# A change to a kernel

A Trainium2 kernel in raw Bass. Each change is traced through the code before it is run; then its result is given, and at the end why.

## The inputs

The reference program's inputs, by name, type and shape:

~~~text
x: float32 [12500, 256]
src: int32 [200000]
dst: int32 [200000]
edge_weight: float32 [200000]
L0_gnn_W: float32 [256, 256]
L0_gnn_b: float32 [256]
L0_gnn_W1: float32 [256, 256]
L0_gnn_b1: float32 [256]
L0_gnn_W2: float32 [256, 256]
L0_gnn_b2: float32 [256]
L0_mix_w_qkv: float32 [256, 768]
L0_mix_b_qkv: float32 [768]
L0_mix_kln_g: float32 [32]
L0_mix_kln_b: float32 [32]
L0_mix_vln_g: float32 [32]
L0_mix_vln_b: float32 [32]
L0_mix_w1: float32 [256, 256]
L0_mix_b1: float32 [256]
L0_mix_w2: float32 [256, 256]
L0_mix_b2: float32 [256]
L0_ffn_gamma: float32 [256]
L0_ffn_beta: float32 [256]
L0_ffn_Wr: float32 [256, 8]
L0_ffn_br: float32 [8]
L0_ffn_W1: float32 [8, 256, 512]
L0_ffn_b1: float32 [8, 512]
L0_ffn_W2: float32 [8, 512, 256]
L0_ffn_b2: float32 [8, 256]
~~~

## The kernel

This version passes the check below. Parts that the changes do not touch are left out, as marked.

~~~python
from contextlib import ExitStack
import concourse.bass as bass
from concourse import mybir
P = 128
N_NODES, D, N_EDGES = 12500, 256, 200000
HEADS, HEADC = 8, 32
N_EXPERTS, HIDDEN = 8, 512
EPS = 1e-5
DC = D // P
HC = HIDDEN // P
BLOCKS = -(-N_NODES // P)
assert BLOCKS % 2 == 0
NODES = BLOCKS * P
PAIRS = BLOCKS // 2
EDGE_COLS = BLOCKS * 16
assert EDGE_COLS * P >= N_EDGES
STEP_TILES = 16
STEPS = 104
TILES = STEPS * STEP_TILES
TILES_USED = N_EDGES // P + BLOCKS
assert TILES >= TILES_USED
FIRST_PAIR = 56
assert all(STEP_TILES * min(FIRST_PAIR + i, STEPS) * BLOCKS >= 2 * (i + 1) * TILES_USED for i in range(PAIRS))
DST_BITS = 14
SPARE = 6
assert ((1 << DST_BITS) - NODES) % (SPARE * P) == 0 and NODES < 1 << DST_BITS and SPARE * D <= TILES
GRANULE_BITS = 3
# ... lines 28 to 34 stand in the diff
PIECES = 6
SAME = 8192.0
GROUP_MASK = 7 << GRANULE_BITS
assert GROUPS_OUT <= 8
NOWHERE = 1 << 17
RANK_COLS = 512 // BLOCKS
RANK_BANKS = -(-LOT // RANK_COLS)
assert LOTS * LOT == EDGE_COLS and LOTS % 4 == 0 and GROUPS_OUT * GRANULE * P < SAME and SLOTS_OUT % 2 == 0
assert PIECES * SLOTS_OUT <= 512 and RANK_BANKS <= 6 and TILES * P < GRANULE * NOWHERE // 2 and LOTS <= P // 2
assert NODES <= 1 << DST_BITS
BANKS_BY_ACT = 3
SIDES = 2
SIDE = LOT // SIDES
assert SIDE * SIDES == LOT
RING = 4
BIAS_PIECES = 3
# ... lines 51 to 55 left out
PARTS = (70, 28)
# ... lines 57 to 60 left out
GROUPS = len(PARTS) * N_EXPERTS
# ... lines 62 to 76 left out
TAIL = 4
BACK_CHUNKS, TAIL_CHUNKS = PARTS[0] // BACK, PARTS[1] // TAIL
assert BACK_CHUNKS * BACK == PARTS[0] and TAIL_CHUNKS * TAIL == PARTS[1] and BACK_CHUNKS % 2 == 0
F32, I32, BF16 = mybir.dt.float32, mybir.dt.int32, mybir.dt.bfloat16
# ... lines 81 to 83 left out
def start_after(eng, sem, count):
    if not isinstance(count, int) or count > 0:
        eng.wait_ge(sem, count)
class Shared:
    pass
def gps_layer(nc, A, out):
    with ExitStack() as whole:
# ... lines 91 to 93 left out
        def sem(name):
            k.sems.append(nc.alloc_semaphore(name=name))
            return k.sems[-1]
# ... lines 97 to 100 left out
        k.sem, k.phase_done = sem, phase_done
        k.sb = lambda name, shape, dt=F32, ctx=whole: ctx.enter_context(nc.sbuf_tensor(name, shape, dt))
        k.ps = lambda name, shape, ctx: ctx.enter_context(nc.psum_tensor(name, shape, F32))
# ... lines 104 to 108 left out
        k.place_dram = nc.dram_tensor("place_dram", [2, LOTS, BLOCKS], BF16).ap()
# ... lines 110 to 175 left out
def sort_phases(k, ctx):
# ... lines 177 to 179 left out
    def lent(columns, dt=F32):
        s.taken += columns
        assert s.taken <= BLOCKS * D
        return room[:, s.taken - columns:s.taken].bitcast(dt)
    s.lent = lent
    s.block2 = lent(EDGE_COLS, BF16).rearrange("p (n two) -> p n two", two=2)
    s.pieces = lent(PIECES * EDGE_COLS // 2, BF16).rearrange("p (v n) -> p v n", v=PIECES)
    s.counts = lent(LOTS * BLOCKS // 2, BF16).rearrange("p (k b) -> p k b", b=BLOCKS)
    s.before = lent(LOT * P // 2, BF16).rearrange("p (c e) -> p c e", e=P)
    s.same = lent(LOT * BLOCKS, BF16).rearrange("p (u c b) -> p u c b", u=2, b=BLOCKS)
    s.step_diff = lent(LOTS * 4 // 2, BF16).rearrange("p (k j) -> p k j", j=4)
    s.not_yet = lent(LOTS)
    s.granule = lent(GROUPS_OUT * P)
# ... lines 193 to 198 stand in the diff
    sort_edges(k, s)
    k.phase_done()
def same_block(dve, s, buf, lot):
    return dve.tensor_tensor(
        s.same[:, buf, :, :].rearrange("p c (b two) -> p c b two", two=2),
        s.iota_b[:, 0:BLOCKS].rearrange("p (b two) -> p b two", two=2).unsqueeze(1).to_broadcast([P, LOT, BLOCKS // 2, 2]),
        s.block2[:, bass.ds(lot * LOT, LOT), :].unsqueeze(2).to_broadcast([P, LOT, BLOCKS // 2, 2]), ALU.is_equal)
def setup(k, s):
    nc, A = k.nc, k.A
    with ExitStack() as ctx:
        sb = lambda name, shape, dt=F32: k.sb(name, shape, dt, ctx)
        lent = s.lent
        s.taken = s.scratch_from
        src, dst, block_i, tmp_i = (lent(EDGE_COLS, I32) for _ in range(4))
        ew = lent(EDGE_COLS)
# ... lines 214 to 228 left out
        granule_i = sb("granule_i", [P, GROUPS_OUT * P], I32)
        granule_col_i = sb("granule_col_i", [P, GROUPS_OUT], I32)
        row_i = sb("row_i", [P, 1], I32)
# ... lines 232 to 239 stand in the diff
        ahead_i = sb("ahead_i", [P, LOTS], I32)
        odd_i = sb("odd_i", [P, LOTS], I32)
        quarter_i = sb("quarter_i", [P, LOTS], I32)
# ... lines 243 to 249 left out
        tiles_v = sb("tiles_v", [P, 2])
# ... lines 251 to 276 left out
        ps_cnt = [k.ps(f"ps_cnt{r}", [P, 512], ctx) for r in range(4)]
        psW = k.ps("psW", [P, 2, 512], ctx)
        psO = k.ps("psO", [P, 512], ctx)
        psC = k.ps("psC", [P, 512], ctx)
# ... lines 281 to 296 stand in the diff
        with nc.Block() as block:
            @block.sync
            def _(sp):
                sp.dma_start(src, A["src"]).then_inc(src_in, 16)
# ... lines 301 to 312 left out
                for at in (*range(0, FIRST_FIELD, SPARE), *range(FIRST_FIELD + BLOCKS, ROW_STEP, SPARE)):
                    sp.dma_start(padded[:, at:at + SPARE, :], spare).then_inc(zeroed, 16)
                for at in range(NODES, 1 << DST_BITS, SPARE * P):
                    sp.dma_start(k.table[at:at + SPARE * P, :].rearrange("(t p) d -> p t d", p=P), spare).then_inc(zeroed, 16)
                sp.wait_ge(rows_cast, 1)
# ... lines 318 to 325 stand in the diff
                sp.dma_start(k.places[:, :], k.places_dram.rearrange("(o b) t -> o (b t)", o=1)).then_inc(places_in, 16)
                sp.wait_ge(places_in, 16)
                sp.wait_ge(place_in, 16)
                sp.wait_ge(zeroed, 144 + 16 * len(range(NODES, 1 << DST_BITS, SPARE * P)))
            @block.scalar
            def _(act):
                with nc.allow_non_contiguous_dma(reason="columns of a few hundred words"):
# ... lines 333 to 342 left out
                                          v.rearrange("(e o) -> e o", o=1)).then_inc(small_in, 16)
                    for c in range(DC):
                        for h in range(HEADS_PER_CHUNK):
# ... lines 346 to 357 stand in the diff
                act.wait_ge(folded, 1)
                act.activation(k.gcn_w[:, :, :], psO[:, :].rearrange("p (c n) -> p c n", c=DC),
                               ACT.Copy).then_inc(fold_copied, 1)
                act.wait_ge(turned_done, 1)
                act.activation(place_rows[:, :, :],
                               ps_cnt[3][0:LOTS, 0:2 * P].rearrange("p (j b) -> p j b", j=2)[:, :, 0:BLOCKS],
                               ACT.Copy).then_inc(rows_cast, 1)
            @block.gpsimd
            def _(pool):
                pool.iota(iota_i[:, :], pattern=[[1, P]], base=0, channel_multiplier=0).then_inc(iota_made, 1)
                pool.iota(step_tile_i[:, :], pattern=[[1, STEP_TILES]], base=0,
                          channel_multiplier=STEP_TILES).then_inc(iota_made, 1)
                pool.iota(row_i[:, :], pattern=[[0, 1]], base=-2, channel_multiplier=1).then_inc(iota_made, 1)
# ... lines 371 to 376 stand in the diff
                pool.memset(tri[:, :], 1.0).then_inc(consts_made, 1)
                pool.memset(differ[:, :], 0.0).then_inc(consts_made, 1)
# ... lines 379 to 381 left out
                pool.affine_select(out=k.ident[:, :], in_=k.ident[:, :], compare_op=ALU.not_equal, fill=1.0,
                                   base=0, pattern=[[-1, P]], channel_multiplier=1).then_inc(diag_made, 1)
                pool.affine_select(out=tri[:, :], in_=tri[:, :], compare_op=ALU.is_gt, fill=0.0,
                                   base=0, pattern=[[1, P]], channel_multiplier=-1).then_inc(diag_made, 1)
                pool.affine_select(out=k.valid[:, :], in_=k.valid[:, :], compare_op=ALU.is_ge, fill=0.0,
                                   base=N_NODES - 1, pattern=[[-P, BLOCKS]],
                                   channel_multiplier=-1).then_inc(diag_made, 1)
                pool.affine_select(out=differ[:, :], in_=differ[:, :], compare_op=ALU.not_equal, fill=1.0,
                                   base=0, pattern=[[-1, P]], channel_multiplier=1).then_inc(diag_made, 1)
# ... lines 391 to 415 stand in the diff
                dve.tensor_copy(s.granule_col, granule_col_i[:, :]).then_inc(const_cast, 1)
                dve.tensor_copy(row[:, :], row_i[:, :]).then_inc(const_cast, 1)
# ... lines 418 to 430 stand in the diff
                dve.tensor_scalar(tmp_i, src, P - 1, 14, ALU.bitwise_and, ALU.logical_shift_left).then_inc(piece_done, 1)
                dve.wait_ge(piece_done, 1)
                dve.tensor_copy(s.pieces[:, 0, :], tmp_i).then_inc(piece_done, 1)
                dve.tensor_scalar(block_i, dst, (P - 1) << 7, None, ALU.bitwise_and).then_inc(piece_done, 1)
                dve.wait_ge(piece_done, 3)
                dve.tensor_copy(s.pieces[:, 1, :], block_i).then_inc(piece_done, 1)
                dve.tensor_scalar(tmp_i, dst, P - 1, None, ALU.bitwise_and).then_inc(piece_done, 1)
                dve.wait_ge(piece_done, 5)
                dve.tensor_copy(s.pieces[:, 2, :], tmp_i).then_inc(piece_done, 1)
# ... lines 440 to 447 stand in the diff
                dve.tensor_tensor(ahead[:, :], upto[:, :], total[:, :], ALU.subtract).then_inc(offs, 1)
                dve.tensor_scalar(edges_i[:, :], upto[:, LOTS - 1:LOTS], float(P - 1), None, ALU.add).then_inc(offs, 1)
                dve.wait_ge(offs, 4)
                dve.tensor_copy(ahead_i[:, :], ahead[:, :]).then_inc(offs, 1)
                dve.tensor_scalar(tiles_i[:, :], edges_i[:, :], 7, None, ALU.arith_shift_right).then_inc(offs, 1)
                dve.wait_ge(offs, 6)
                dve.tensor_scalar(odd_i[:, :], ahead_i[:, :], GRANULE - 1, None, ALU.bitwise_and).then_inc(offs, 1)
                dve.tensor_scalar(quarter_i[:, :], ahead_i[:, :], GRANULE_BITS, None, ALU.arith_shift_right).then_inc(offs, 1)
                dve.tensor_scalar(tiles[:, :], tiles_i[:, :], 1.0, None, ALU.max).then_inc(offs, 1)
                dve.wait_ge(offs, 9)
                dve.tensor_tensor(run_i[:, :], odd_i[:, :], total[:, :], ALU.add).then_inc(offs, 1)
                dve.tensor_scalar(tiles_v[:, 0:1], tiles[:, :], is_block[:, :], None, ALU.mult).then_inc(offs, 1)
                dve.scalar_tensor_tensor(out=key_part[:, :], in0=nowhere[:, :], scalar=2048.0 / NOWHERE, in1=tiles[:, :],
                                         op0=ALU.mult, op1=ALU.add).then_inc(rank_step, 1)
                dve.wait_ge(rank_step, 2)
                dve.scalar_tensor_tensor(out=key[:, :], in0=key_part[:, :], scalar=float(P), in1=row[:, :],
                                         op0=ALU.mult, op1=ALU.add).then_inc(rank_step, 1)
                dve.wait_ge(rank_step, 3)
                dve.tensor_scalar(key_diag[:, :], k.ident[:, :], key[:, :], None, ALU.mult).then_inc(rank_step, 1)
                dve.wait_ge(offs, 11)
                dve.tensor_scalar(run3_i[:, :], run_i[:, :], float(GRANULE - 1), None, ALU.add).then_inc(offs, 1)
                dve.wait_ge(offs, 12)
                dve.tensor_scalar(run4_i[:, :], run3_i[:, :], GRANULE_BITS, None, ALU.arith_shift_right).then_inc(offs, 1)
# ... lines 471 to 473 left out
                dve.tensor_scalar(smaller[:, :], psC[:, 3 * P:4 * P], key[:, :], None, ALU.is_gt).then_inc(rank_step, 1)
                dve.tensor_tensor(rest, ew, s.pieces[:, 3, :], ALU.subtract).then_inc(piece_done, 1)
                dve.wait_ge(piece_done, 8)
                dve.tensor_copy(s.pieces[:, 4, :], rest).then_inc(piece_done, 1)
                dve.wait_ge(piece_done, 9)
                dve.tensor_tensor(rest2, rest, s.pieces[:, 4, :], ALU.subtract).then_inc(piece_done, 1)
                dve.wait_ge(starts_done, 1)
                dve.tensor_copy(start[:, :], ps_cnt[1][:, 64:66]).then_inc(offs, 1)
# ... lines 482 to 524 left out
                dve.tensor_scalar(k.perm[:, :], ps_cnt[0][0:1, 0:BLOCKS + AHEAD], 2.0, None, ALU.add).then_inc(rank_step, 1)
                dve.tensor_scalar(short[:, :], k.valid[:, BLOCKS - 1:BLOCKS], -1.0, 1.0, ALU.mult, ALU.add).then_inc(rank_step, 1)
                dve.wait_ge(rank_step, 8)
                dve.tensor_scalar(cut_off[:, :], ps_cnt[0][:, 0:BLOCKS], float(BLOCKS - 3), short[:, :], ALU.is_equal,
                                  ALU.mult).then_inc(rank_step, 1)
                dve.wait_ge(rank_step, 9)
                dve.tensor_scalar(k.valid[:, :], cut_off[:, :], -1.0, 1.0, ALU.mult, ALU.add).then_inc(rank_step, 1)
# ... lines 532 to 544 left out
                for c in range(DC):
                    for t in range(2):
                        dve.scalar_tensor_tensor(
                            out=k.wkv[:, c, t * D:(t + 1) * D].rearrange("p (h e) -> p h e", e=HEADC),
                            in0=kv_mean[:, c, t, :].unsqueeze(2).to_broadcast([P, HEADS, HEADC]), scalar=-1.0 / HEADC,
                            in1=view[:, c, 1 + t, :, :], op0=ALU.mult, op1=ALU.add).then_inc(centred, 1)
                for t in range(2):
                    dve.scalar_tensor_tensor(
                        out=k.bkv[:, t * D:(t + 1) * D].rearrange("p (h e) -> p h e", e=HEADC),
                        in0=b_mean[:, t, :].unsqueeze(2).to_broadcast([1, HEADS, HEADC]), scalar=-1.0 / HEADC,
                        in1=bview[:, 1 + t, :, :], op0=ALU.mult, op1=ALU.add).then_inc(centred, 1)
                dve.tensor_tensor(k.bias_sum, k.bias_sum, k.bias_tmp, ALU.add).then_inc(centred, 1)
                dve.wait_ge(folded, 2)
# ... lines 558 to 576 stand in the diff
                pe.matmul(psC[:, 3 * P:4 * P], k.ones[:, :], key_diag[:, :], start=True, stop=True).then_inc(keys_spread, 1)
                pe.wait_ge(big_in, 6 * 16)
                pe.wait_ge(small_in, 16 * N_SMALL_DMAS)
# ... lines 580 to 584 left out
                pe.matmul(ps_cnt[1][:, 0:LOTS], tri[:, :], run4[:, :], start=True, stop=True)
                pe.wait_ge(rank_step, 5)
                pe.matmul(ps_cnt[1][:, 64:66], smaller[:, :], tiles_v[:, :], start=True, stop=True).then_inc(starts_done, 1)
# ... lines 588 to 594 left out
                pe.matmul(ps_cnt[2][:, 0:LOTS], differ[:, :], shift[:, :], start=True, stop=True).then_inc(diff_done, 1)
                for j in range(2):
                    last = pe.transpose(ps_cnt[3][0:LOTS, j * P:(j + 1) * P], place_part[:, j, :], k.ident[:, :])
                last.then_inc(turned_done, 1)
                pe.matmul(psC[:, 0:P], k.ones[:, :], diag[:, :], start=True, stop=True).then_inc(start_row, 1)
                pe.wait_ge(rank_step, 6)
                pe.matmul(ps_cnt[0][:, 0:P], k.ones[:, :], perm_diag[:, :], start=True, stop=True).then_inc(perm_spread, 1)
# ... lines 602 to 613 left out
def sort_edges(k, s):
# ... lines 615 to 617 left out
    with ctx:
        sb = lambda name, shape, dt=F32: k.sb(name, shape, dt, ctx)
# ... lines 620 to 625 left out
        q = sb("sort_q", [P, LOT])
        others = sb("sort_others", [P, 2, BLOCKS])
        own = sb("sort_own", [P, 1])
        q_i = sb("sort_q_i", [P, LOT], I32)
        lane_i = sb("sort_lane_i", [P, LOT], I32)
        high_i = sb("sort_high_i", [P, LOT], I32)
        low_i = sb("sort_low_i", [P, LOT], I32)
        slot_i = sb("sort_slot_i", [P, LOT], I32)
        lane2 = sb("sort_lane2", [P, LOT, 2], BF16)
        slot2 = sb("sort_slot2", [P, LOT, 2], BF16)
        rec = sb("sort_rec", [P, 2, SLOTS_OUT, 2])
        moved = sb("sort_moved", [P, GROUPS_OUT])
        addr = sb("sort_addr", [P, 2, GROUPS_OUT], I32)
        ps_rank = [k.ps(f"ps_rank{g}", [P, 512], ctx) for g in range(RANK_BANKS)]
        ps_out = k.ps("ps_out", [P, 512], ctx)
# ... lines 641 to 647 stand in the diff
            k.sem("sort_" + name) for name in ("same_done ranked reduced q_done split_done slot_done lane2_done slot2_done lane_done "
            "eq_done valued_done piece2_done passed_done moved_done shifted addr_done out_done rec_done held own_made picked "
            "act_ranked").split())
        BY_DVE = RANK_BANKS - BANKS_BY_ACT
        COLS_BY_ACT = RANK_COLS * BANKS_BY_ACT
        REDUCED_CREDIT, PICK_CREDIT, ONE, TWO, VALUED_CREDIT = BY_DVE, COLS_BY_ACT, 1, 2, 2 * SIDES
        SCATTERS = 16 * GROUPS_OUT
        cols = lambda g: range(g * RANK_COLS, min((g + 1) * RANK_COLS, LOT))
        pairs = lambda a: a.rearrange("p (n two) -> p n two", two=2)
        def lots(eng, body):
            for h in range(2):
                body(h, h, 0, 2)
            with eng.Fori(1, LOTS // 2 - 1) as i:
# ... lines 661 to 666 left out
        with nc.Block() as block:
            @block.sync
            def _(sp):
                for c in range(EARLY_CHUNKS):
                    for u, at in enumerate(k.naturals(sp, EARLY_CHUNK * c, EARLY_CHUNK)):
                        n = EARLY_CHUNK * c + u
                        sp.dma_start(k.x_early[:, n:n + 1, :], x_blocks[:, bass.ds(at, 1), :]).then_inc(early_in, 16)
                sp.wait_ge(early_in, 16 * EARLY_CHUNK * EARLY_CHUNKS)
            @block.gpsimd
            def _(pool):
                def body(n, h, i, left):
                    pool.wait_ge(rec_done, n + 1 + ONE)
                    pool.wait_ge(addr_done, n + 1)
                    pool.sem_inc(held, 1)
# ... lines 681 to 690 left out
            def _(act):
                act.wait_ge(own_made, 1)
                def picks(n, h):
                    act.wait_ge(q_done, n + ONE)
                    for g in range(BANKS_BY_ACT):
                        act.wait_ge(act_ranked, BANKS_BY_ACT * n + g + 1)
                        for m in cols(g):
                            at = (m - cols(g).start) * BLOCKS
                            act.wait_ge(picked, COLS_BY_ACT * n + m - 1 + PICK_CREDIT)
# ... lines 700 to 705 stand in the diff
                    for side in range(SIDES):
                        act.activation(piece2[:, h, side, :, :, :],
                                       s.pieces[:, :, bass.ds(n * LOT + side * SIDE, SIDE)].unsqueeze(3).to_broadcast(
                                           [P, PIECES, SIDE, 2]), ACT.Copy).then_inc(piece2_done, 1)
# ... lines 710 to 715 stand in the diff
            def _(dve):
                dve.memset(own[:, :], -SAME).then_inc(own_made, 1)
                dve.sem_inc(reduced, REDUCED_CREDIT)
                dve.sem_inc(picked, PICK_CREDIT)
                dve.sem_inc(q_done, ONE)
                dve.sem_inc(valued_done, VALUED_CREDIT)
                dve.sem_inc(rec_done, ONE)
                dve.sem_inc(shifted, ONE)
                def positions(n):
                    for g in range(BANKS_BY_ACT, RANK_BANKS):
                        c = cols(g)
# ... lines 727 to 733 left out
                    dve.wait_ge(q_done, n + 1 + ONE)
                    dve.tensor_scalar(lane_i[:, :], q_i[:, :], GRANULE_BITS, P - 1, ALU.arith_shift_right,
                                      ALU.bitwise_and).then_inc(split_done, 1)
                    dve.tensor_scalar(high_i[:, :], q_i[:, :], 7, GROUP_MASK, ALU.arith_shift_right,
                                      ALU.bitwise_and).then_inc(split_done, 1)
                    dve.tensor_scalar(low_i[:, :], q_i[:, :], GRANULE - 1, None, ALU.bitwise_and).then_inc(split_done, 1)
                    dve.wait_ge(split_done, 3 * n + 3)
                    dve.tensor_tensor(slot_i[:, :], high_i[:, :], low_i[:, :], ALU.bitwise_or).then_inc(slot_done, 1)
                    dve.tensor_copy(lane2[:, :, :], lane_i[:, :].unsqueeze(2).to_broadcast([P, LOT, 2])).then_inc(lane2_done, 1)
                    dve.wait_ge(slot_done, n + 1)
                    dve.tensor_copy(slot2[:, :, :], slot_i[:, :].unsqueeze(2).to_broadcast([P, LOT, 2])).then_inc(slot2_done, 1)
                def routes(n, h):
                    dve.wait_ge(lane2_done, n + 1)
                    dve.tensor_tensor(in_lane[:, h, :, :].rearrange("p c (l two) -> p c l two", two=2),
                                      pairs(s.iota_b).unsqueeze(1).to_broadcast([P, LOT, P // 2, 2]),
                                      lane2[:, :, :].unsqueeze(2).to_broadcast([P, LOT, P // 2, 2]),
                                      ALU.is_equal).then_inc(lane_done, 1)
                    dve.wait_ge(slot2_done, n + 1)
                    dve.tensor_tensor(in_slot[:, :, :].rearrange("p c (s two) -> p c s two", two=2),
                                      pairs(s.iota_b[:, 0:SLOTS_OUT]).unsqueeze(1).to_broadcast([P, LOT, SLOTS_OUT // 2, 2]),
                                      slot2[:, :, :].unsqueeze(2).to_broadcast([P, LOT, SLOTS_OUT // 2, 2]),
                                      ALU.is_equal).then_inc(eq_done, 1)
                    dve.wait_ge(eq_done, n + 1)
                    for side in range(SIDES):
                        dve.wait_ge(piece2_done, SIDES * n + side + 1)
                        dve.tensor_tensor(
                            valued[:, h, side, :, :, :].rearrange("p v c (s two) -> p v c s two", two=2),
                            in_slot[:, side * SIDE:(side + 1) * SIDE, :].rearrange("p c (s two) -> p c s two", two=2).unsqueeze(
# ... lines 762 to 770 stand in the diff
                    dve.wait_ge(out_done, n + 1)
                    dve.tensor_reduce(rec[:, h, :, :], OUT.rearrange("p (w j) s -> p s w j", w=2), AX.X,
                                      ALU.add).then_inc(rec_done, 1)
                for h in range(2):
                    same_block(dve, s, h, h).then_inc(same_done, 1)
# ... lines 776 to 781 stand in the diff
                        positions(n + 1)
                    leave(n, h, i)
                lots(dve, body)
# ... lines 785 to 792 stand in the diff
                            pe.wait_ge(picked, COLS_BY_ACT * (n - 1) + RANK_COLS * (g + 1) + PICK_CREDIT)
                        else:
# ... lines 795 to 800 stand in the diff
                                             start=False, stop=(m == c[-1]), skip_group_check=True)
                        last.then_inc(act_ranked if g < BANKS_BY_ACT else ranked, 1)
                def moves(n, h):
                    pe.wait_ge(passed_done, n + 1)
                    pe.wait_ge(shifted, n + ONE)
                    for g in range(GROUPS_OUT):
                        last = pe.matmul(MOVED[:, g, :], passed[:, h, g * P:(g + 1) * P],
                                         s.step_diff[:, bass.ds(n, 1), 0:3][:, 0, :], start=True, stop=True)
                    last.then_inc(moved_done, 1)
                def compact(n, h):
                    pe.wait_ge(lane_done, n + 1)
                    pe.wait_ge(rec_done, n + ONE)
                    for c in range(LOT):
                        side, at = c // SIDE, c % SIDE
                        if at == 0:
                            pe.wait_ge(valued_done, SIDES * n + side + 1 + VALUED_CREDIT)
                        last = pe.matmul(OUT, in_lane[:, h, c, :], valued[:, h, side, :, at, :], start=(c == 0),
# ... lines 818 to 828 stand in the diff
    nc, A = k.nc, k.A
    TRIPS = TILES // P
    GROUP = P // 2
# ... lines 832 to 839 left out
    HIGH, LOW = P // 32, 32
    EW_PIECES = 3
    WIDE = EW_PIECES * HIGH
    HALF_BANK = GROUP // 2
    READY = [BLOCKS * P * j // TILES_USED for j in range(TRIPS)] + [BLOCKS]
# ... lines 845 to 848 left out
    with ExitStack() as ctx:
        sb = lambda name, shape, dt=F32: k.sb(name, shape, dt, ctx)
        lent = k.acc[:, BLOCKS - 2 * TRIPS:, :].rearrange("p (r g) w -> p r g w", r=2)
# ... lines 852 to 858 left out
        pieces = bias_room[:, 0:2 * D].bitcast(BF16)[:, 0:BIAS_PIECES * D].rearrange("p (v d) -> p v d", d=D)
# ... lines 860 to 865 left out
        high2 = sb("rows_high2", [P, TILES, 2], BF16)
        low2 = sb("rows_low2", [P, TILES, 2], BF16)
        last_ew3 = sb("rows_ew3", [P, TILES - FIRST, EW_PIECES, 2], BF16)
        iota_b = sb("rows_iota_b16", [P, LOW], BF16)
# ... lines 870 to 873 left out
        at_high = sb("rows_at_high", [P, GROUP, HIGH], BF16)
        at_low = sb("rows_at_low", [P, 2, GROUP, LOW], BF16)
# ... lines 876 to 908 left out
        pairs = lambda a: a.rearrange("p (n two) -> p n two", two=2)
# ... lines 910 to 914 left out
        with nc.Block() as block:
            @block.sync
            def _(sp):
                for n, g in enumerate(range(0, TRIPS, 4)):
                    part = slice(g, span(g).stop)
# ... lines 920 to 934 left out
                def put_table(j):
                    at = k.naturals(sp, READY[j], len(ready(j)))
# ... lines 937 to 1018 left out
            def _(dve):
# ... lines 1020 to 1027 left out
                def inverses(c):
                    at = slice(blocks_of(c).start, blocks_of(c).stop)
# ... lines 1030 to 1056 left out
                for n, g in enumerate(range(0, TRIPS, 4)):
                    part = slice(g, span(g).stop)
# ... lines 1059 to 1061 left out
                for n, (w, g) in enumerate(turns):
                    part = slice(g * P, span(g).stop * P)
# ... lines 1064 to 1084 left out
                def one_hots(g):
                    r = g % 2
                    part = slice(g * GROUP, (g + 1) * GROUP)
# ... lines 1088 to 1105 left out
                def keep(g):
# ... lines 1107 to 1109 left out
                    for q in range(2):
                        at = g % 2 * GROUP + q * HALF_BANK
# ... lines 1112 to 1162 left out
            def _(pe):
# ... lines 1164 to 1183 left out
                for g in range(GROUPS_T + 2):
                    r = g % 2
                    if g < GROUPS_T:
# ... lines 1187 to 1189 left out
                        for t in range(GROUP):
                            at = t % HALF_BANK * WIDE
# ... lines 1192 to 1214 left out
def gather_and_mix(k):
# ... lines 1216 to 1224 left out
    SLOT = STEP_TILES // 2
    WIDE = P + 1
    with ExitStack() as ctx:
        sb = lambda name, shape, dt=F32: k.sb(name, shape, dt, ctx)
# ... lines 1229 to 1273 left out
        two = lambda bank: bank.rearrange("p (c n) -> p c n", c=2)
# ... lines 1275 to 1279 left out
        both = range(2)
# ... lines 1281 to 1334 left out
        with nc.Block() as block:
# ... lines 1336 to 1502 left out
            def _(dve):
# ... lines 1504 to 1515 left out
                def make_pick(h, t):
                    made = dve.tensor_scalar(pick[:, h, t, :], k.iota_row[:, :], loc[:, h, t:t + 1], ewt[:, h, t:t + 1],
# ... lines 1518 to 1561 left out
                def shifted():
# ... lines 1563 to 1627 left out
                def step(n, h, mode, base, q, turn):
# ... lines 1629 to 1636 left out
                    for t in range(STEP_TILES):
                        make_pick(1 - h, t)
                        half, at = t // SLOT, t % SLOT
# ... lines 1640 to 1665 left out
            def _(pe):
# ... lines 1667 to 1778 left out
                def step(n, h, mode, base, q, turns):
# ... lines 1780 to 1783 left out
                    for t in range(STEP_TILES):
# ... lines 1785 to 1794 left out
                        half, at = t // SLOT, t % SLOT
# ... lines 1796 to 1812 left out
def route(k):
    nc = k.nc
    with ExitStack() as ctx:
        sb = lambda name, shape, dt=F32: k.sb(name, shape, dt, ctx)
# ... lines 1817 to 1821 left out
        gap = sb("gap", [P, BLOCKS])
# ... lines 1823 to 1825 left out
        SLOT = 2 * TOP
        halves = range(len(PARTS))
        size = N_EXPERTS * TOP * BLOCKS
        keep, count = (k.arena[:, n * size:(n + 1) * size] for n in range(2))
# ... lines 1830 to 1838 left out
        base = sb("base4", [P, GROUPS])
# ... lines 1840 to 1865 left out
        def lent(n):
            begin = taken[0]
            taken[0] += n // 2
            return free[:, begin:begin + n // 2].bitcast(BF16)
# ... lines 1870 to 1885 left out
        shape = [P, BLOCKS, N_EXPERTS]
# ... lines 1887 to 1896 left out
        with nc.Block() as block:
# ... lines 1898 to 1917 left out
            def _(pool):
# ... lines 1919 to 1924 left out
                pool.iota(code_i[:, :], pattern=[[FEW * ROW_STEP, BLOCKS // FEW]], base=FIRST_FIELD * ROW_STEP,
                          channel_multiplier=1).then_inc(made, 1)
                pool.wait_ge(tri_made, 1)
                pool.affine_select(out=tri[:, :], in_=tri[:, :], compare_op=ALU.is_gt, fill=0.0,
                                   base=0, pattern=[[1, P]], channel_multiplier=-1).then_inc(made, 1)
                pool.memset(powers[:, :, :], 0.0).then_inc(powers_made, 1)
                for u in range(X_UNROLL + 1):
                    pool.wait_ge(powers_made, 1 + 2 * u)
                    for h in range(2):
                        pool.affine_select(out=powers[:, h, :], in_=powers[:, h, :], compare_op=ALU.not_equal,
                                           fill=float(GROUPS ** u), base=P * h - u, pattern=[[-X_UNROLL, X_TRIPS]],
                                           channel_multiplier=1).then_inc(powers_made, 1)
# ... lines 1937 to 2044 left out
            def _(pe):
                pe.wait_ge(counted, 1)
                pe.wait_ge(made, ALL_MADE)
                for f in halves:
                    last = of_part(count, f)[:, :, TOP * PARTS[f] - 1]
                    pe.matmul(ps_n[:, f * N_EXPERTS:(f + 1) * N_EXPERTS], tri[:, :], last, start=True, stop=True)
                    total = pe.matmul(ps_n[:, GROUPS + f * N_EXPERTS:GROUPS + (f + 1) * N_EXPERTS], k.ones[:, :], last,
# ... lines 2052 to 2069 left out
def experts(k):
    nc, A = k.nc, k.A
    with ExitStack() as ctx:
        sb = lambda name, shape, dt=F32: k.sb(name, shape, dt, ctx)
# ... lines 2074 to 2140 left out
        with nc.Block() as block:
            @block.sync
            def _(sp):
# ... lines 2144 to 2168 left out
                for c in range(TAIL_CHUNKS):
                    if c >= TAILS:
                        sp.wait_ge(tail_added, TOP * TAIL * (c - TAILS + 1))
                    at = PARTS[0] + c * TAIL
# ... lines 2173 to 2343 left out
~~~

## The check

Each version is built for the chip and then run in the instruction-level simulator with its race detector on. The run must end, and the outputs must be finite and agree with the reference within bounds. A version can fail by a data race, a semaphore race, a deadlock, NaN or inf, wrong values, a read of memory that it has not written, or a refusal by the build. The simulator fills memory that was never written with NaN and refuses most reads of bytes that still belong to an earlier tile.

## Change 1, to the kernel above

~~~diff
--- before.py
+++ after.py
@@ -28,7 +28,14 @@
 GRANULE = 1 << GRANULE_BITS
 LOT = 28
 LOTS = EDGE_COLS // LOT
-CNT_ROWS = LOT + 2
+PLACE_ROW = 32
+CNT_ROWS = PLACE_ROW + 2
+assert LOT <= PLACE_ROW
+LOW_BLOCKS, HIGH_BLOCKS, SIDE_BY_SIDE = 8, 16, 2
+HIST_ROWS, HIST_COLS = SIDE_BY_SIDE * HIGH_BLOCKS, SIDE_BY_SIDE * LOW_BLOCKS
+HIST_LOTS = 512 // HIST_COLS
+HIST_BANKS = -(-(EDGE_COLS // LOT) // HIST_LOTS)
+assert LOW_BLOCKS * HIGH_BLOCKS >= BLOCKS and LOT % SIDE_BY_SIDE == 0 and HIST_BANKS == 2
 EARLY_CHUNK, EARLY_CHUNKS = 4, 3
 GROUPS_OUT = -(-(LOT * P + BLOCKS * 2 * (GRANULE - 1)) // (GRANULE * P))
 SLOTS_OUT = GROUPS_OUT * GRANULE
@@ -193,6 +200,7 @@
     s.granule_col = lent(GROUPS_OUT)
     s.earlier = lent(P // 2, BF16)
     s.iota_b = lent(P // 2, BF16)
+    s.choose = lent(LOT, BF16)
     s.scratch_from = s.taken
     setup(k, s)
     k.phase_done()
@@ -232,8 +240,20 @@
         row = sb("row", [P, 1])
         is_block = sb("is_block", [P, 1])
         nowhere = sb("nowhere", [P, 1])
-        choose = sb("choose", [P, 2 * CNT_ROWS], BF16)
-        ones_b = sb("ones_b", [P, 1], BF16)
+        row_before = sb("row_before", [P, 1])
+        far = sb("far", [P, 1])
+        gap_i = sb("gap_i", [HIST_ROWS, LOW_BLOCKS, BLOCKS], I32)
+        gap = sb("gap_of_blocks", [HIST_ROWS, LOW_BLOCKS, BLOCKS])
+        high_of_row_i = sb("high_of_row_i", [P, SIDE_BY_SIDE], I32)
+        high_of_row = sb("high_of_row", [P, SIDE_BY_SIDE])
+        to_block = sb("to_block", [HIST_ROWS, SIDE_BY_SIDE, LOW_BLOCKS, BLOCKS])
+        hist = sb("hist", [HIST_ROWS, LOTS, HIST_COLS])
+        two_lots = s.same.rearrange("p u c b -> p (u c b)")
+        n_high, n_low = 2 * LOT * HIGH_BLOCKS, 2 * LOT * LOW_BLOCKS
+        at_high = two_lots[:, 0:2 * n_high].rearrange("p (u c b) -> p u c b", u=2, b=HIGH_BLOCKS)
+        at_low = two_lots[:, 2 * n_high:2 * (n_high + n_low)].rearrange("p (u c b) -> p u c b", u=2, b=LOW_BLOCKS)
+        high2, low2 = (s.pieces[:, 2 * j:2 * j + 2, :].rearrange("p v n -> p (v n)").rearrange("p (n two) -> p n two", two=2)
+                       for j in range(2))
         total = sb("total", [P, LOTS])
         upto = sb("upto", [P, LOTS])
         ahead = sb("ahead", [P, LOTS])
@@ -281,16 +301,16 @@
         src_in, dst_in, ew_in, small_in, big_in = (k.sem(n) for n in ("src_in", "dst_in", "ew_in", "small_in", "big_in"))
         iota_made, consts_made, diag_made = k.sem("iota_made"), k.sem("consts_made"), k.sem("diag_made")
         zero_made, zeroed = k.sem("zero_made"), k.sem("zeroed")
-        (const_cast, split_done, same_done, hist_done, cnt_copied, total_done, offs, starts_done, diff_done, turned_done,
+        (const_cast, split_done, pair_high, pair_low, hist_done, cnt_copied, total_done, offs, starts_done, diff_done, turned_done,
          rows_cast, place_out, place_in, start_row, piece_done) = (
-            k.sem(n) for n in ("const_cast split_done same_done hist_done cnt_copied total_done offs starts_done diff_done "
+            k.sem(n) for n in ("const_cast split_done pair_high pair_low hist_done cnt_copied total_done offs starts_done diff_done "
                                "turned_done rows_cast place_out place_in start_row piece_done").split())
         wT_ready, wT_copied = k.sem("wT_ready"), k.sem("wT_copied")
         folded, fold_copied, wq_ready = k.sem("folded"), k.sem("fold_copied"), k.sem("wq_ready")
         centred, places_ready, tiles_begun = k.sem("centred"), k.sem("places_ready"), k.sem("tiles_begun")
         places_out, places_in = k.sem("places_out"), k.sem("places_in")
         rank_step, keys_spread, perm_spread = k.sem("rank_step"), k.sem("keys_spread"), k.sem("perm_spread")
-        HIST_CREDIT, CNT_CREDIT = 2, 4
+        counts_cleared, before_step, select_step = k.sem("counts_cleared"), k.sem("before_step"), k.sem("select_step")
         rows = lambda w: w.rearrange("(c p) n -> p c n", p=P)
         col = lambda b: b.rearrange("(c p) -> p c", p=P)
         heads_q = A["b_qkv"].rearrange("(h t e) -> h t e", t=3, e=HEADC)
@@ -318,8 +338,8 @@
                 with nc.allow_non_contiguous_dma(reason="rows of 98 words, two for each lot"):
                     sp.dma_start(k.place_dram.rearrange("j k b -> k j b"), place_rows[:, :, :]).then_inc(place_out, 16)
                 sp.wait_ge(place_out, 16)
-                sp.wait_ge(total_done, 1)
-                sp.dma_start(s.counts[0:2, :, :], k.place_dram).then_inc(place_in, 16)
+                sp.wait_ge(counts_cleared, 1)
+                sp.dma_start(s.counts[PLACE_ROW:PLACE_ROW + 2, :, :], k.place_dram).then_inc(place_in, 16)
                 sp.wait_ge(places_ready, 1)
                 sp.dma_start(k.places_dram, places_i[0:STEPS, :]).then_inc(places_out, 16)
                 sp.wait_ge(places_out, 16)
@@ -346,12 +366,11 @@
                             act.dma_start(k.bq[h * HEADC:(h + 1) * HEADC, c:c + 1],
                                           heads_q[c * HEADS_PER_CHUNK + h, 0:1, :].rearrange("o e -> e o")
                                           ).then_inc(small_in, 16)
-                act.sem_inc(cnt_copied, CNT_CREDIT)
-                with act.Fori(0, LOTS // 4) as i:
-                    for r in range(4):
-                        act.wait_ge(hist_done, 4 * i + r + 1 + HIST_CREDIT)
-                        act.activation(s.counts[0:CNT_ROWS, bass.ds(4 * i + r, 1), :],
-                                       ps_cnt[r][0:CNT_ROWS, 0:BLOCKS].unsqueeze(1), ACT.Copy).then_inc(cnt_copied, 1)
+                act.wait_ge(hist_done, LOTS // 2)
+                for g in range(HIST_BANKS):
+                    n = min(HIST_LOTS, LOTS - g * HIST_LOTS)
+                    act.activation(hist[:, g * HIST_LOTS:g * HIST_LOTS + n, :].rearrange("p k b -> p (k b)"),
+                                   ps_cnt[g][0:HIST_ROWS, 0:n * HIST_COLS], ACT.Copy).then_inc(cnt_copied, 1)
                 for w, to in enumerate((gcn_WT, k.wqT)):
                     act.wait_ge(wT_ready, w + 1)
                     act.activation(to[:, :, :], psW[:, :, 0:D], ACT.Copy).then_inc(wT_copied, 1)
@@ -371,6 +390,9 @@
                 pool.iota(granule_i[:, :], pattern=[[1, GROUPS_OUT * P]], base=0, channel_multiplier=0).then_inc(iota_made, 1)
                 pool.iota(granule_col_i[:, :], pattern=[[P, GROUPS_OUT]], base=NOWHERE // 2,
                           channel_multiplier=1).then_inc(iota_made, 1)
+                pool.iota(gap_i[:, :, :], pattern=[[-1, LOW_BLOCKS], [1, BLOCKS]], base=0, channel_multiplier=0).then_inc(iota_made, 1)
+                pool.iota(high_of_row_i[:, :], pattern=[[-LOW_BLOCKS * HIGH_BLOCKS, SIDE_BY_SIDE]], base=0,
+                          channel_multiplier=LOW_BLOCKS).then_inc(iota_made, 1)
                 pool.memset(zero, 0.0).then_inc(zero_made, 1)
                 pool.memset(k.ones[:, :], 1.0).then_inc(consts_made, 1)
                 pool.memset(k.ident[:, :], 0.0).then_inc(consts_made, 1)
@@ -391,25 +413,41 @@
                 pool.wait_ge(diag_made, 4)
                 pool.affine_select(out=differ[:, :], in_=differ[:, :], compare_op=ALU.not_equal, fill=-1.0,
                                    base=1, pattern=[[-1, P]], channel_multiplier=1).then_inc(diag_made, 1)
+                pool.memset(s.counts[0:CNT_ROWS, :, :], 0.0).then_inc(counts_cleared, 1)
             @block.vector
             def _(dve):
-                dve.wait_ge(iota_made, 5)
+                dve.wait_ge(iota_made, 7)
                 dve.tensor_copy(s.iota_b, iota_i[:, :]).then_inc(const_cast, 1)
                 dve.wait_ge(src_in, 16)
+                dve.tensor_scalar(block_i, src, 10, None, ALU.arith_shift_right).then_inc(split_done, 1)
+                dve.tensor_scalar(tmp_i, src, 7, LOW_BLOCKS - 1, ALU.arith_shift_right, ALU.bitwise_and).then_inc(split_done, 1)
+                dve.wait_ge(split_done, 2)
+                dve.tensor_copy(high2, block_i.unsqueeze(2).to_broadcast([P, EDGE_COLS, 2])).then_inc(split_done, 1)
+                dve.tensor_copy(low2, tmp_i.unsqueeze(2).to_broadcast([P, EDGE_COLS, 2])).then_inc(split_done, 1)
+                dve.memset(s.choose, 0.0).then_inc(const_cast, 1)
+                dve.wait_ge(const_cast, 2)
+                dve.memset(s.choose[:, LOT:LOT + 1], 1.0).then_inc(const_cast, 1)
+                dve.memset(tiles_v[:, 1:2], 1.0).then_inc(rank_step, 1)
+                dve.wait_ge(split_done, 4)
+                pairs = lambda a: a.rearrange("p (n two) -> p n two", two=2)
+                for i in range(LOTS // 2):
+                    h = i % 2
+                    part = slice(2 * LOT * i, 2 * LOT * (i + 1))
+                    start_after(dve, hist_done, i - 1)
+                    for at, of, count, made in ((at_high, high2, HIGH_BLOCKS, pair_high), (at_low, low2, LOW_BLOCKS, pair_low)):
+                        shape = [P, 2 * LOT, count // 2, 2]
+                        dve.tensor_tensor(at[:, h, :, :].rearrange("p c (b two) -> p c b two", two=2),
+                                          pairs(s.iota_b[:, 0:count]).unsqueeze(1).to_broadcast(shape),
+                                          of[:, part, :].unsqueeze(2).to_broadcast(shape), ALU.is_equal).then_inc(made, 1)
                 dve.tensor_scalar(block_i, src, 7, None, ALU.arith_shift_right).then_inc(split_done, 1)
-                dve.wait_ge(split_done, 1)
+                dve.tensor_copy(high_of_row[:, :], high_of_row_i[:, :]).then_inc(select_step, 1)
+                dve.tensor_copy(gap[:, :, :], gap_i[:, :, :]).then_inc(select_step, 1)
+                dve.wait_ge(split_done, 5)
                 dve.tensor_copy(s.block2, block_i.unsqueeze(2).to_broadcast([P, EDGE_COLS, 2])).then_inc(split_done, 1)
-                dve.memset(choose[:, :], 0.0).then_inc(const_cast, 1)
-                dve.wait_ge(const_cast, 2)
-                dve.memset(choose[:, CNT_ROWS + 1:CNT_ROWS + 2], 1.0).then_inc(const_cast, 1)
-                dve.memset(ones_b[:, :], 1.0).then_inc(const_cast, 1)
-                dve.memset(tiles_v[:, 1:2], 1.0).then_inc(rank_step, 1)
-                dve.wait_ge(split_done, 2)
-                dve.sem_inc(hist_done, HIST_CREDIT)
-                with dve.Fori(0, LOTS // 2) as i:
-                    for h in range(2):
-                        dve.wait_ge(hist_done, 2 * i + h - 1 + HIST_CREDIT)
-                        same_block(dve, s, h, 2 * i + h).then_inc(same_done, 1)
+                dve.wait_ge(select_step, 2)
+                for d in range(SIDE_BY_SIDE):
+                    dve.tensor_scalar(to_block[:, d, :, :], gap[:, :, :], high_of_row[0:HIST_ROWS, d:d + 1], None,
+                                      ALU.is_equal).then_inc(select_step, 1)
                 dve.tensor_copy(k.iota_row[:, :], iota_i[:, :]).then_inc(const_cast, 1)
                 dve.tensor_copy(step_tile[:, :], step_tile_i[:, :]).then_inc(const_cast, 1)
                 dve.tensor_copy(s.granule, granule_i[:, :]).then_inc(const_cast, 1)
@@ -418,13 +456,18 @@
                 dve.wait_ge(diag_made, 5)
                 dve.scalar_tensor_tensor(out=s.earlier, in0=k.ident[:, :], scalar=SAME, in1=tri[:, :], op0=ALU.mult,
                                          op1=ALU.add).then_inc(const_cast, 1)
-                dve.wait_ge(const_cast, 9)
+                dve.wait_ge(const_cast, 8)
                 dve.tensor_scalar(is_block[:, :], row[:, :], float(BLOCKS - 2), None, ALU.is_lt).then_inc(const_cast, 1)
+                dve.tensor_scalar(far[:, :], row[:, :], float(PLACE_ROW) - 2.5, -float(P), ALU.is_gt, ALU.mult).then_inc(before_step, 1)
+                dve.wait_ge(before_step, 1)
+                dve.scalar_tensor_tensor(out=row_before[:, :], in0=row[:, :], scalar=2.0, in1=far[:, :], op0=ALU.add,
+                                         op1=ALU.add).then_inc(before_step, 1)
+                dve.wait_ge(before_step, 2)
                 dve.tensor_scalar(s.before[0:CNT_ROWS, :, :],
                                   k.iota_row[0:CNT_ROWS, 0:LOT].unsqueeze(2).to_broadcast([CNT_ROWS, LOT, P]),
-                                  row[0:CNT_ROWS, :], None, ALU.is_gt).then_inc(const_cast, 1)
+                                  row_before[0:CNT_ROWS, :], None, ALU.is_gt).then_inc(const_cast, 1)
                 dve.memset(total[:, :], 0.0).then_inc(const_cast, 1)
-                dve.wait_ge(const_cast, 11)
+                dve.wait_ge(const_cast, 10)
                 dve.tensor_scalar(nowhere[:, :], is_block[:, :], -float(NOWHERE), float(NOWHERE), ALU.mult,
                                   ALU.add).then_inc(const_cast, 1)
                 dve.wait_ge(dst_in, 16)
@@ -440,8 +483,8 @@
                 dve.wait_ge(ew_in, 16)
                 dve.tensor_copy(s.pieces[:, 3, :], ew).then_inc(piece_done, 1)
                 dve.wait_ge(total_done, 1)
-                dve.wait_ge(const_cast, 13)
-                dve.tensor_copy(total[0:BLOCKS, :], ps_cnt[0][0:BLOCKS, 0:LOTS]).then_inc(offs, 1)
+                dve.wait_ge(const_cast, 12)
+                dve.tensor_copy(total[0:BLOCKS, :], ps_cnt[2][0:BLOCKS, 0:LOTS]).then_inc(offs, 1)
                 dve.wait_ge(offs, 1)
                 dve.tensor_tensor_scan(upto[:, :], k.ones[:, 0:LOTS], total[:, :], 0.0, ALU.mult, ALU.add).then_inc(offs, 1)
                 dve.wait_ge(offs, 2)
@@ -558,19 +601,23 @@
                 dve.tensor_tensor(k.gcn_c[:, :], psC[:, 256:256 + DC], gcn_b1[:, :], ALU.add).then_inc(fold_copied, 1)
             @block.tensor
             def _(pe):
-                pe.wait_ge(const_cast, 4)
-                with pe.Fori(0, LOTS // 4) as i:
-                    for r in range(4):
-                        pe.wait_ge(same_done, 4 * i + r + 1)
-                        pe.wait_ge(cnt_copied, 4 * i + r - 3 + CNT_CREDIT)
-                        for c in range(LOT):
-                            last = pe.matmul(ps_cnt[r][0:CNT_ROWS, 0:BLOCKS], choose[:, CNT_ROWS - 1 - c:2 * CNT_ROWS - 1 - c],
-                                             s.same[:, r % 2, c, :], start=(c == 0), stop=(c == LOT - 1))
-                        last.then_inc(hist_done, 1)
-                pe.wait_ge(cnt_copied, LOTS + CNT_CREDIT)
-                for n in range(LOTS):
-                    last = pe.matmul(ps_cnt[0][0:BLOCKS, n:n + 1], s.counts[0:CNT_ROWS, n, :], ones_b[0:CNT_ROWS, :],
-                                     start=True, stop=True)
+                for i in range(LOTS // 2):
+                    h = i % 2
+                    pe.wait_ge(pair_high, i + 1)
+                    pe.wait_ge(pair_low, i + 1)
+                    for c in range(0, 2 * LOT, SIDE_BY_SIDE):
+                        lot, at = 2 * i + c // LOT, c % LOT
+                        bank = ps_cnt[lot // HIST_LOTS][0:HIST_ROWS, lot % HIST_LOTS * HIST_COLS:][:, 0:HIST_COLS]
+                        last = pe.matmul(bank, at_high[:, h, c:c + SIDE_BY_SIDE, :].rearrange("p c b -> p (c b)"),
+                                         at_low[:, h, c:c + SIDE_BY_SIDE, :].rearrange("p c b -> p (c b)"), start=(at == 0),
+                                         stop=(at + SIDE_BY_SIDE == LOT))
+                    last.then_inc(hist_done, 1)
+                pe.wait_ge(cnt_copied, HIST_BANKS)
+                pe.wait_ge(select_step, 2 + SIDE_BY_SIDE)
+                for d in range(SIDE_BY_SIDE):
+                    for b in range(LOW_BLOCKS):
+                        last = pe.matmul(ps_cnt[2][0:BLOCKS, 0:LOTS], to_block[:, d, b, :], hist[:, :, d * LOW_BLOCKS + b],
+                                         start=(d == 0 and b == 0), stop=(d + 1 == SIDE_BY_SIDE and b + 1 == LOW_BLOCKS))
                 last.then_inc(total_done, 1)
                 pe.wait_ge(diag_made, 5)
                 pe.wait_ge(rank_step, 4)
@@ -641,7 +688,9 @@
         ps_addr = k.ps("ps_addr", [P, 512], ctx)
         OUT = ps_out[:, 0:PIECES * SLOTS_OUT].rearrange("p (v s) -> p v s", v=PIECES)
         MOVED = ps_addr[:, 0:3 * GROUPS_OUT].rearrange("p (g j) -> p g j", j=3)
+        COUNTED = [ps_addr[0:LOT, (1 + h) * P:(1 + h) * P + BLOCKS] for h in range(2)]
         scattered = [k.sem(f"scattered{h}") for h in range(2)]
+        counted, cnt_kept = k.sem("sort_counted"), k.sem("sort_cnt_kept")
         (same_done, ranked, reduced, q_done, split_done, slot_done, lane2_done, slot2_done, lane_done, eq_done,
          valued_done, piece2_done, passed_done, moved_done, shifted, addr_done, out_done, rec_done, held, own_made, picked,
          act_ranked) = (
@@ -700,6 +749,10 @@
                             last = act.activation(others[:, (m + h) % 2, :], ps_rank[g][:, at:at + BLOCKS], ACT.Relu, bias=own[:, :],
                                                   accum_out=q[:, m:m + 1])
                             last.then_inc(picked, 1)
+                def keep_counts(n, h):
+                    act.wait_ge(counted, n + 1)
+                    act.activation(s.counts[0:LOT, bass.ds(n, 1), :], COUNTED[h].unsqueeze(1), ACT.Copy).then_inc(cnt_kept, 1)
+                keep_counts(0, 0)
                 picks(0, 0)
                 def body(n, h, i, left):
                     act.wait_ge(valued_done, SIDES * (n - 1) + VALUED_CREDIT)
@@ -710,6 +763,7 @@
                     act.wait_ge(moved_done, n - 1 + TWO)
                     act.activation(passed[:, h, :], s.granule, ACT.Sign, bias=s.not_yet[:, bass.ds(n, 1)]).then_inc(passed_done, 1)
                     if left > 0:
+                        keep_counts(n + 1, 1 - h)
                         picks(n + 1, 1 - h)
                 lots(act, body)
             @block.vector
@@ -762,9 +816,10 @@
                                 1).to_broadcast([P, PIECES, SIDE, SLOTS_OUT // 2, 2]),
                             piece2[:, h, side, :, :, :].unsqueeze(3).to_broadcast([P, PIECES, SIDE, SLOTS_OUT // 2, 2]),
                             ALU.mult).then_inc(valued_done, 1)
-                def leave(n, h, i):
+                def lift(n):
                     dve.wait_ge(moved_done, n + 1 + TWO)
                     dve.tensor_reduce(moved[:, :], MOVED, AX.X, ALU.add).then_inc(shifted, 1)
+                def leave(n, h, i):
                     start_after(dve, scattered[h], SCATTERS * i)
                     dve.wait_ge(shifted, n + 1 + ONE)
                     dve.tensor_tensor(addr[:, h, :], moved[:, :], s.granule_col, ALU.add).then_inc(addr_done, 1)
@@ -776,6 +831,7 @@
                 positions(0)
                 def body(n, h, i, left):
                     routes(n, h)
+                    lift(n)
                     if left > 1:
                         same_block(dve, s, h, n + 2).then_inc(same_done, 1)
                     if left > 0:
@@ -785,8 +841,14 @@
             @block.tensor
             def _(pe):
                 pe.sem_inc(moved_done, TWO)
+                def count(n, h):
+                    pe.wait_ge(same_done, n + 1)
+                    pe.wait_ge(shifted, n - 1 + ONE)
+                    for c in range(LOT):
+                        last = pe.matmul(COUNTED[h], s.choose[:, LOT - c:2 * LOT - c], s.same[:, h, c, :], start=(c == 0),
+                                         stop=(c == LOT - 1))
+                    last.then_inc(counted, 1)
                 def ranks(n, h):
-                    pe.wait_ge(same_done, n + 1)
                     for g in range(RANK_BANKS):
                         c = cols(g)
                         if g < BANKS_BY_ACT:
@@ -795,6 +857,9 @@
                             pe.wait_ge(reduced, BY_DVE * (n - 1) + g - BANKS_BY_ACT + 1 + REDUCED_CREDIT)
                         pe.matmul(ps_rank[g][:, 0:BLOCKS * len(c)], s.earlier, s.same[:, h, c.start:c.stop, :],
                                   start=True, stop=False, skip_group_check=True)
+                    pe.wait_ge(cnt_kept, n + 1)
+                    for g in range(RANK_BANKS):
+                        c = cols(g)
                         for m in c:
                             last = pe.matmul(ps_rank[g][:, (m - c.start) * BLOCKS:(m - c.start + 1) * BLOCKS],
                                              s.before[0:CNT_ROWS, m, :], s.counts[0:CNT_ROWS, bass.ds(n, 1), :][:, 0, :],
@@ -818,11 +883,13 @@
                                          stop=(c == LOT - 1))
                     last.then_inc(out_done, 1)
                 for h in range(2):
+                    count(h, h)
                     ranks(h, h)
                 def body(n, h, i, left):
                     moves(n, h)
                     compact(n, h)
                     if left > 1:
+                        count(n + 2, h)
                         ranks(n + 2, h)
                 lots(pe, body)
 def degrees_rows_table(k):
~~~

### Trace

1. Hunks in order.
- Constants: `PLACE_ROW` 32, `CNT_ROWS` 34, `HIST_ROWS` 32, `HIST_COLS` 16, `HIST_LOTS` 32, `HIST_BANKS` 2. LOTS = 1568/28 = 56, BLOCKS = 98, GROUPS_OUT = ceil(4956/1024) = 5.
- `s.choose`: lent, 56 bf16 columns.
- New SBUF tensors; `at_high`, `at_low` alias `s.same`; `high2`, `low2` alias `s.pieces[0:2]`, `[2:4]`.
- Semaphores: `pair_high`, `pair_low`, `counts_cleared`, `before_step`, `select_step`; credits removed.
- SP: places go to `counts[32:34]` after `counts_cleared`.
- ACT: two copies, `ps_cnt[0..1]` to `hist`.
- Pool: two iotas, memset of `counts[0:34]`.
- DVE: high/low one-hots, `to_block`, `row_before`, `const_cast` 9/11/13 become 8/10/12, `total` from `ps_cnt[2]`.
- PE: new histogram and totals.
- Sort: `COUNTED` in `ps_addr`, `keep_counts`, `lift`, `count`, `ranks` split in two loops.

2. Shapes and space. `two_lots` has 2·28·98 = 5488 bf16; needed 2·(896+448) = 2688. `high2` is 2·1568 = 3136 = EDGE_COLS·2. New SBUF: three tensors of 3136, 3136, 6272 bytes plus `hist` 3584, about 16 KiB; the total cannot be formed from the printed lines. `COUNTED[0]` is columns 128..226, `COUNTED[1]` 256..354, `MOVED` 0..15, all one bank. Place DMA at partition 32, ACT copy at partition 0.

3. Setup DVE, `block_i` and `tmp_i` reuse. `split_done`: 1, 2 the shifts; 3, 4 the copies; `wait_ge(split_done, 4)` precedes the loop, so the rewrite of `block_i` (5) follows its read. `block2` copy waits 5 and gives 6. The later `block_i` write for `dst` comes after `wait_ge(before_step, 1)`, an increment by a later DVE instruction; the Trainium skill, page "PSUM — Partial Sum Buffer", calls the VectorE queue strict FIFO. The `tmp_i` rewrite follows `split_done` 4.

4. `const_cast` count. iota_b 1, choose memsets 2 and 3, iota_row 4, step_tile 5, granule 6, granule_col 7, row 8, earlier 9, is_block 10, before 11, total 12, nowhere 13. Wait 8 covers `row`, 10 covers `is_block`, 12 covers `total`. Each is the old value less the removed `ones_b`. The loop reads `iota_b` after `wait_ge(const_cast, 2)`.

5. One-hot ring. Trip i writes half i%2 after `hist_done >= i-1`: i=2 needs PE trip 0 finished, the last reader of half 0; i=27 needs 26, trip 25, half 1. PE waits `pair_high`, `pair_low` ≥ i+1. Final `hist_done` = 28 = `LOTS // 2`, matching ACT.

6. Are `high2`/`low2` overwritten while read? They are read only by DVE in the loop. `pieces[:, 0]` is written after waits on `select_step` 2 and `piece_done` 1, both from later DVE instructions. Closed.

7. Histogram values. lhsT [128, 32] holds high one-hots of two columns, rhs [128, 16] low one-hots. Diagonal block d: row d·16+hi, column d·8+lo. `gap` = blk − b; `high_of_row` = 8p − 128d; equality gives blk = 8(p−16d)+b = 8·hi+lo. For d=1 and p<16 the block is negative, for d=0 and p≥16 it is ≥128: no match, so off-diagonal terms drop. Each lot's group finishes before the next `start`, which clears bits, not data. Bank 0 holds lots 0–31, bank 1 columns 0..384; ACT copies exactly those, after all PE writes. Totals go to `ps_cnt[2]` after `cnt_copied` 2 and `select_step` 4.

8. Removed waits. The old `pe.wait_ge(const_cast, 4)` and the `cnt_copied` waits go; PE's later writes to `ps_cnt[0]`, `[1]` follow `cnt_copied` 2. The `differ` matmul rewrites `ps_cnt[2][:, 0:LOTS]`, which DVE reads for `total`. It follows `pe.wait_ge(rank_step, 4)`, incremented after `offs` 9, downstream of that read. SP no longer waits on `total_done`; `counts[32:34]` is now touched in setup only by the memset, which it waits for.

9. `before`. row = p−2; `far` = −128 when p−2 > 29.5, so p ≥ 32. `row_before` = p below 32, negative for 32, 33 (always 1). Rows 28–31: m > p never holds, and `counts` there are zero from the memset, not NaN. `choose[:, 28-c:56-c]` has its one at index c. Count of column c lands in row c.

10. Sort, deadlock. PE: count0, ranks0, count1, ranks1, then moves0, compact0, count2. count0 needs `shifted` ≥ 0, count1 ≥ 1 (credit). ACT: keep0, picks0, body0 (passed0, keep1, picks1). ranks0 gets `cnt_kept` 1 from keep0. ranks1's first loop needs picks0 and DVE positions(0); `cnt_kept` 2 comes from keep1, which needs `counted` 2, already issued. DVE body0: routes0, lift0 waits moves0, which follows ranks1; ranks1 needs nothing after lift0. count(n+2) needs `shifted` ≥ n+2, which is lift(n), and `same_done` n+3, issued right after it. compact(n) needs `rec_done` from leave(n−1). No cycle.

11. `ps_addr` bank, three engines. The same skill page states that any two engines on one bank × quadrant collide, even at different columns and even read against read.
- PE count(n+2) against DVE lift(n): ordered by `shifted`.
- PE moves(n+1) against ACT keep(n+2): moves(n+1) follows ranks(n+2), which holds `wait_ge(cnt_kept, n+3)`.
- ACT keep(n+2) against lift(n): `counted` follows count(n+2), after lift(n). Against lift(n+1): it waits moves(n+1), after `cnt_kept` n+3.
- moves(n) against lift(n−1): `shifted` ≥ n+1, kept.
- PE count(m) against ACT keep(m−1): count(m) follows ranks(m−1) with `cnt_kept` ≥ m; prologue count1 follows ranks0 likewise.
- Last trips: keep55 precedes moves54 through ranks55.
Every pair has a wait.

12. Written-bits in `ps_addr` and `ps_rank`. count groups are contiguous; `moves` uses `start=True, stop=True`. The rank groups stay open across six separate banks, each started once and accumulated later; no other `start` hits them in between.

13. `s.same` reuse. same_block(n+2) overwrites half h, read by count(n) and ranks(n). It follows lift(n), which waits moves(n), issued after both; matmuls complete in program order. `counts[0:28, n]` is written by keep(n) before `cnt_kept` n+1 and read only by ranks(n). Moving `same_done` wait into `count` still precedes ranks.

14. Weighing. No fault followed from the printed lines. The riskiest new access is the ACT read of `COUNTED` in the bank shared with `MOVED`, closed by `pe.wait_ge(cnt_kept, n + 1)` in `ranks` and `pe.wait_ge(shifted, n - 1 + ONE)` in `count`. Residual risk is SBUF space in setup, which cannot be summed. The version is expected to pass.

Verdict before the run: it passes the check (chance of passing: 66 in 100).

### Result

The version passed the check.

## Why change 1 passed

A near version failed with a data race:

~~~text
PsumBankConflict: PSUM bank conflict (core 0): DVE READ(ps_addr) and the earlier PE WRITE(ps_addr) both use PSUM bank 7, partitions 0-31, and nothing orders them: the earlier instruction is PE instruction #999 and engine DVE is only synchronized with PE instructions through #953.
Prior Instruction I-2462 :  PE Matmult out=[dt.float32@ps_addr_set+128:[[512, 28], [1, 98]]] in=[dt.bfloat16@acc_set+23282:[[50176, 128], [1, 98]], dt.bfloat16@acc_set+28997:[[50176, 128], [1, 28]]] start_tensor_calc=False stop_tensor_calc=False tile_size=(128, 32) tile_position=(0, 0) 
[cut]
~~~

From that version to this one:

~~~diff
--- before.py
+++ after.py
@@ -817,7 +817,8 @@
                             piece2[:, h, side, :, :, :].unsqueeze(3).to_broadcast([P, PIECES, SIDE, SLOTS_OUT // 2, 2]),
                             ALU.mult).then_inc(valued_done, 1)
-                def leave(n, h, i):
+                def lift(n):
                     dve.wait_ge(moved_done, n + 1 + TWO)
                     dve.tensor_reduce(moved[:, :], MOVED, AX.X, ALU.add).then_inc(shifted, 1)
+                def leave(n, h, i):
                     start_after(dve, scattered[h], SCATTERS * i)
                     dve.wait_ge(shifted, n + 1 + ONE)
@@ -831,4 +832,5 @@
                 def body(n, h, i, left):
                     routes(n, h)
+                    lift(n)
                     if left > 1:
                         same_block(dve, s, h, n + 2).then_inc(same_done, 1)
@@ -842,4 +844,5 @@
                 def count(n, h):
                     pe.wait_ge(same_done, n + 1)
+                    pe.wait_ge(shifted, n - 1 + ONE)
                     for c in range(LOT):
                         last = pe.matmul(COUNTED[h], s.choose[:, LOT - c:2 * LOT - c], s.same[:, h, c, :], start=(c == 0),
~~~

The weakest place is `ps_addr`, where the new `COUNTED` (columns 128..226 and 256..354) shares a bank with `MOVED` (columns 0..15). The Trainium skill, page "PSUM — Partial Sum Buffer", states the deciding rule: two engines on one bank × quadrant collide even at disjoint columns.

The message names a PE write at `ps_addr_set+128:[[512, 28], [1, 98]]`, which is `COUNTED[0]`, and a DVE read of the bank, the `tensor_reduce` of `MOVED`. In the near version that reduce stood in `leave`, after `same_block(dve, s, h, n + 2)`. `count(n + 2)` was released by `same_done` alone, and the reduce waited on `moved_done`, which covers only `moves(n)`. The pair is likely `count(2, 0)` against trip 0's reduce.

Here `lift(n)` runs before `same_block` and brings `shifted` to n + 2, the value that `pe.wait_ge(shifted, n - 1 + ONE)` asks for in `count(n + 2)`. The next reduce waits for `moves(n + 1)`, issued after that count. `pe.wait_ge(cnt_kept, n + 1)` in `ranks` keeps the ACT copy apart from later users of the bank.

In the original kernel the printed lines show only `moves` writing this bank, ordered by `moved_done` and `shifted`. Either edit alone: not run. On the chip: not run.

The trace in hindsight. Step 11 decided it: it treated `ps_addr` by bank, and its first item, count(n+2) against lift(n) "ordered by `shifted`", is the pair behind the near version's conflict. It left count(n+2) against lift(n+1) unlisted; `moved_done` from moves(n+1) orders that pair. The result settles the space doubt of steps 2 and 14: the 16128 bytes per partition of the four large new tensors fit the build. Step 6 ("read only by DVE") and step 8 ("only by the memset") also covered left-out setup lines without saying so. Step 10 rested on the left-out waits in `positions` and the scatter.

To carry over. When a change puts a new matmul output into free columns of a PSUM bank that another engine already reads, list every pair of engines on that bank × quadrant per loop trip and find the wait that orders each pair; disjoint columns do not separate them.
